# A change to a kernel

A Trainium2 kernel in Tile for eight cores. Each change is traced through the code before it is run; then its result is given, and at the end why.

## The inputs

From the reference program:

~~~python
kernel_name = 'mk_conv_seq_d2_conv_nchw192_914bc8'
~~~

The reference program's inputs, by name, type and shape, before any split over the cores:

~~~text
x: bfloat16 [8, 192, 64, 64]
L0_conv_ln_w: bfloat16 [192]
L0_conv_ln_b: bfloat16 [192]
L0_conv_in_proj_w: bfloat16 [384, 192]
L0_conv_conv_w: bfloat16 [192, 1, 3, 3]
L0_conv_conv_b: bfloat16 [192]
L0_conv_x_proj_w: bfloat16 [4, 20, 192]
L0_conv_dt_proj_w: bfloat16 [4, 192, 12]
L0_conv_dt_proj_b: bfloat16 [4, 192]
L0_conv_A_log: bfloat16 [4, 192, 4]
L0_conv_Ds: bfloat16 [4, 192]
L0_conv_out_norm_w: bfloat16 [192]
L0_conv_out_norm_b: bfloat16 [192]
L0_conv_out_proj_w: bfloat16 [192, 192]
L1_conv_g_w: bfloat16 [96, 192]
L1_conv_g_b: bfloat16 [96]
L1_conv_theta_w: bfloat16 [96, 192]
L1_conv_theta_b: bfloat16 [96]
L1_conv_phi_w: bfloat16 [96, 192]
L1_conv_phi_b: bfloat16 [96]
L1_conv_W_w: bfloat16 [192, 96]
L1_conv_W_b: bfloat16 [192]
~~~

## The kernel

This version passes the check below. Parts that the changes do not touch are left out, as marked.

~~~python
from contextlib import ExitStack
import ml_dtypes
import numpy as np
from concourse import mybir
from concourse.kernels.custom_comms.mesh import tile_mesh_allgather_device
BF = mybir.dt.bfloat16
F32 = mybir.dt.float32
I32 = mybir.dt.int32
AF = mybir.ActivationFunctionType
OP = mybir.AluOpType
AX = mybir.AxisListType
ET = mybir.EngineType
SLOTS = [0, 2, 1, 3]
S_MAX, S_MIN = 1e36, 1e-25
def input_shard_spec():
    return {"x": (("core_a", "core_b", "hbm"), None, None, None)}
def _consts():
    c = {}
    c["ident"] = np.eye(128)
    c["ones"] = np.ones((128, 256)) / 192.0
    rep = np.zeros((128, 4, 128))
    for s in range(4):
        for n in range(4):
            for d in range(32):
                rep[32 * s + d, s, 32 * n + d] = 1
    c["rep"] = rep.reshape(128, 512)
    ssum = np.zeros((128, 32))
    for n in range(4):
# ... lines 29 to 39 left out
    c["blk"] = blk
    ua = np.zeros((128, 4, 64))
    for j in range(4):
        for s in range(2):
            for d in range(32):
                ua[32 * j + d, j, 32 * s + d] = 1
    c["ua"] = ua.reshape(128, 256)
    ub = np.zeros((128, 2, 2, 64))
    for h in range(2):
# ... lines 49 to 54 left out
def kernel(tc, ins, outs):
# ... lines 56 to 58 left out
    W = {
# ... lines 60 to 63 left out
    mm = nc.tensor.matmul
    top = ExitStack()
    P = top.enter_context(tc.sbuf_pool(name="pers", bufs=1))
    PS = top.enter_context(tc.psum_pool(name="psb", bufs=3))
    PSY = top.enter_context(tc.psum_pool(name="psy", bufs=2))
    def big():
        return PS.tile([128, 1024], F32, name="big")
    cs_ = _consts()
    call = np.concatenate([cs_[k] for k in cs_], axis=1).astype(bf)
    ctile = P.tile([128, call.shape[1]], BF, name="consts")
    C = {}
# ... lines 75 to 79 left out
    ones = C["ones"].rearrange("p (s m) -> p s m", s=2)
    rep = C["rep"].rearrange("p (k m) -> p k m", k=4)
    selbc = C["selbc"].rearrange("p (k m) -> p k m", k=4)
    ua = C["ua"].rearrange("p (k m) -> p k m", k=4)
    ub = C["ub"].rearrange("p (h j m) -> p h j m", h=2, j=2)
    uA = P.tile([128, 4096], BF, name="uA")
    uB = P.tile([128, 2048], BF, name="uB")
    xdbl = P.tile([128, 4096], BF, name="xdbl")
    zdram = nc.dram_tensor("zscratch", [6, 128, 1024], BF)
    wx = P.tile([128, 2, 128], BF, name="wx")
    wth = P.tile([128, 2, 96], BF, name="wth")
    wph = P.tile([128, 2, 96], BF, name="wph")
    wg = P.tile([128, 2, 96], BF, name="wg")
    wwT = P.tile([128, 192], BF, name="wwT")
    wdt = P.tile([128, 6, 4, 32], BF, name="wdt")
    V1 = P.tile([128, 56], F32, name="V1")
    Aneg = P.tile([128, 24], F32, name="Aneg")
    VA = P.tile([128, 2, 8], F32, name="VA")
    VAb = P.tile([128, 2, 8], BF, name="VAb")
    V3 = P.tile([96, 2], F32, name="V3")
    V3b = P.tile([96, 2], BF, name="V3b")
    eps = P.tile([128, 1], F32, name="eps")
    rbias = P.tile([128, 2], F32, name="rbias")
    ibias = P.tile([128, 2], F32, name="ibias")
    zbias = P.tile([128, 6], F32, name="zbias")
    dsum = P.tile([128, 2], F32, name="dsum")
    wow = P.tile([128, 6, 192], BF, name="wow")
    wob = P.tile([128, 6, 192], BF, name="wob")
    dselA = P.tile([128, 128], BF, name="dselA")
    dselB = P.tile([128, 2, 64], BF, name="dselB")
    def full_mm(os_, w, cs, rAs, rB, hs=(0, 1)):
        for o, rA in zip(os_, rAs):
            mm(o, w[:, 0, cs], rA, start=True, stop=False)
        for o, h in zip(os_, hs):
            hr = slice(64 * h, 64 * h + 64)
            mm(o, w[hr, 1, cs], rB[hr, :], start=False, stop=True)
    def halves(p):
        return [p[:, 0:512], p[:, 512:1024]]
    ysball = P.tile([128, 6144], BF, name="ysball")
    ysb = [ysball[:, 1024 * j : 1024 * j + 1024] for j in range(6)]
    xhA = [ysball[:, 2048 + 1024 * i : 3072 + 1024 * i].rearrange("p (h l) -> p h l", h=2) for i in range(4)]
    xhB_ = P.tile([128, 2048], BF, name="xhB")
    xhB = [xhB_[:, 512 * i : 512 * i + 512] for i in range(4)]
    win = P.tile([128, 2, 384], BF, name="win")
    xdram = nc.dram_tensor("xscratch", [4, 8, 4096], BF)
    QB = top.enter_context(tc.sbuf_pool(name="bc", bufs=1))
    Bs = [QB.tile([128, 4096], BF, name=f"B{s}") for s in range(4)]
    Cs = [QB.tile([128, 4096], BF, name=f"C{s}") for s in range(4)]
    QD = top.enter_context(tc.sbuf_pool(name="dt", bufs=2))
    top_manual = ExitStack()
    top_manual.enter_context(tc.manual_schedule(engines={ET.PE, ET.Activation, ET.DVE, ET.Pool, ET.SP}))
    xdV = Bs[2]
    uAV = uA[:].rearrange("p (h w) -> p w h", h=64)
    uBV = uB[:].rearrange("p (h w) -> p w h", h=32)
    def order(flat, vert, s, c):
        return flat[:, 512 * c : 512 * c + 512] if s < 2 else vert[:, 8 * c : 8 * c + 8, :]
    def xd(s, c):
        return order(xdbl, xdbl[:].rearrange("p (h w) -> p w h", h=64), s, c)
    def bc_pe(s, w, c2, copy):
        p = big()
        for e in range(2):
            mm(p[:, 512 * e : 512 * e + 512], selbc[:, 2 * s + w, :], xd(s, 2 * c2 + e), start=True, stop=True)
        copy((Bs, Cs)[w][s][:, 1024 * c2 : 1024 * c2 + 1024], p[:])
    with tc.sbuf_pool(name="pre1", bufs=1) as Q1, tc.sbuf_pool(name="pre", bufs=2) as Q:
        xA, xB, warm = Bs[1], Cs[1][:, 0:2048], Cs[1][:, 2048:2560]
        diag = Cs[2][:, 0:2304].rearrange("p (a t m) -> p a t m", a=2, t=9)
        t_in = [Bs[3][:, 256 * m : 256 * m + 256] for m in range(3)]
        t_q = [Bs[3][:, 768 + 256 * m : 1024 + 256 * m] for m in range(3)]
        winr = Bs[3][:, 1536:2304].rearrange("p (s m) -> p s m", s=2)
        t_w = Bs[3][:, 2304:2496].rearrange("p (s m) -> p s m", s=2)
        t_or = Bs[3][:, 2496:2880].rearrange("p (s m) -> p s m", s=2)
        S3 = Bs[3][0:2, 2880:2976]
        wzrep = Cs[3][:, 0:1536].rearrange("p (s j q d) -> p s j q d", s=2, j=6, q=4)
        wo_t = [Cs[3][:, 1536 + 768 * a : 2304 + 768 * a].rearrange("p (j q d) -> p j q d", j=6, q=4) for a in range(2)]
        wdup = Cs[3][:, 3072:3328].rearrange("p (s m) -> p s m", s=2)
        wo_r = [t.rearrange("p (j c) -> p j c", j=6) for t in (Cs[3][:, 3328:4096], Bs[3][:, 2976:3744])]
        xAh = xA[:].rearrange("p (h l) -> p h l", h=2)
        xvh = xv[0:128, :].rearrange("p (h l) -> p h l", h=2)
        nc.vector.memset(warm, 0.0)
        nc.vector.memset(eps[:], 1e-5)
        nc.scalar.dma_start(out=ctile[:, 0:384], in_=nc.inline_tensor(call[:, 0:384].copy(), name="cst")[:, :])
        cst = nc.inline_tensor(call[:, 384:].copy(), name="cst2")
        S2 = Q1.tile([8, 256], BF, name="S2")
# ... lines 163 to 175 left out
        cw_r = Q1.tile([128, 2, 9], BF, name="cw_r")
# ... lines 177 to 179 left out
        nc.sync.dma_start(out=cw_r[64:128, 1, :], in_=cw[128:192, :])
        nc.scalar.preload_act_table_set("natural_log_exp_and_others")
        nc.sync.dma_start(out=ctile[:, 384:], in_=cst[:, :])
        t_x = Q1.tile([128, 256], BF, name="t_x")
        t_dt = Q1.tile([128, 2, 4, 32], BF, name="t_dt")
        S1 = Q1.tile([56, 128], BF, name="S1")
        AL = Q1.tile([56, 128], BF, name="AL")
        cwf = Q1.tile([128, 2, 9], F32, name="cwf")
        padA = Q1.tile([128, 66, 66], BF, name="padA")
        padB = Q1.tile([128, 34, 66], BF, name="padB")
        nc.gpsimd.memset(t_x[:], 0.0)
        nc.gpsimd.memset(t_dt[:], 0.0)
        nc.gpsimd.memset(S1[:], 0.0)
        nc.gpsimd.memset(wdt[:], 0.0)
        for t, n in ((padA, 66), (padB, 34)):
            nc.gpsimd.memset(t[:, :, 0:1], 0.0)
# ... lines 196 to 221 left out
        def tr(o, i):
            n = i.shape[0]
            nc.tensor.transpose(o, i, ident[0:n, 0:n])
        def small():
            return PSY.tile([128, 512], F32, name="sm", tag="y")
        def put(t, rows, dst, col, dup=nc.vector.tensor_copy, evac=nc.vector.tensor_copy):
            if dup:
                dup(t[0:rows, 192:256], t[0:rows, 128:192])
            pb = small()[:].bitcast(BF)
            tr(pb[:, 0:rows], t[0:rows, 0:128])
            tr(pb[:, 128 : 128 + rows], t[0:rows, 128:256])
            evac(
                dst[:, :, col : col + rows], pb[:, 0:256].rearrange("p (s m) -> p s m", s=2)[:, :, 0:rows]
            )
        allm = slice(0, 128)
        fill = []
        mub, cA, cB, sA, sB, rsd = {}, {}, {}, {}, {}, {}
        def M(i):
            p = big()
            full_mm(halves(p), ones, allm, [xAh[:, h, 512 * i : 512 * i + 512] for h in range(2)], xB[:, 512 * i : 512 * i + 512])
            mub[i] = Q.tile([128, 2, 512], BF, name="mub")
            nc.scalar.copy(mub[i][:].rearrange("p h c -> p (h c)"), p[:])
        def S(i):
            cA[i] = Q.tile([128, 2, 512], BF, name="cA", bufs=3)
            cB[i] = Q.tile([128, 512], BF, name="cB", bufs=3)
            sA[i] = Q.tile([128, 2, 512], BF, name="sA")
            sB[i] = Q.tile([128, 512], BF, name="sB")
            for h in range(2):
                hr = slice(64 * h, 64 * h + 64)
                nc.vector.tensor_tensor(cB[i][hr, :], xB[hr, 512 * i : 512 * i + 512], mub[i][hr, h, :], OP.subtract)
            nc.gpsimd.tensor_tensor(sB[i][:], cB[i][:], cB[i][:], OP.mult)
            nc.vector.tensor_tensor(cA[i][:], xAh[:, :, 512 * i : 512 * i + 512], mub[i][:], OP.subtract)
            nc.vector.tensor_tensor(sA[i][:], cA[i][:], cA[i][:], OP.mult)
        def V(i):
            p = big()
            full_mm(halves(p), ones, allm, [sA[i][:, 0, :], sA[i][:, 1, :]], sB[i])
            lv = Q.tile([128, 1024], F32, name="lv")
            rsd[i] = Q.tile([128, 2, 512], BF, name="rs")
            nc.scalar.activation(lv[:], p[:], AF.Ln, bias=eps[:])
            nc.scalar.activation(rsd[i][:].rearrange("p h c -> p (h c)"), lv[:], AF.Exp, scale=-0.5)
        def H(i):
            nc.vector.tensor_tensor(xhA[i], cA[i][:], rsd[i][:], OP.mult)
            for h in range(2):
                hr = slice(64 * h, 64 * h + 64)
                nc.vector.tensor_tensor(xhB[i][hr, :], cB[i][hr, :], rsd[i][hr, h, :], OP.mult)
        def I(i):
            pa = big()
            full_mm(halves(pa), win, slice(0, 128), [xhA[i][:, 0, :], xhA[i][:, 1, :]], xhB[i])
            nc.scalar.activation(
                padA[:, 1:65, 1:65].rearrange("p (h r) c -> p h r c", h=2)[:, :, 8 * i : 8 * i + 8, :],
                pa[:].rearrange("p (h r c) -> p h r c", h=2, r=8),
                AF.Identity,
                bias=ibias[:, 0:1],
            )
            pb = small()
# ... lines 277 to 284 left out
        def halo():
            pb = small()
            full_mm([pb[0:64, 0:64]], win, slice(128, 192), [xhA[0][:, 1, 0:64]], xhB[0][:, 0:64], (1,))
            full_mm([pb[64:128, 0:64]], win, slice(128, 192), [xhA[3][:, 0, 448:512]], xhB[3][:, 448:512], (0,))
            nc.vector.tensor_scalar(padB[0:64, 33, 1:65], pb[0:64, 0:64], ibias[0:64, 1:2], None, OP.add)
            nc.vector.tensor_scalar(padB[64:128, 0, 1:65], pb[64:128, 0:64], ibias[64:128, 1:2], None, OP.add)
        def vecs(r):
            nc.vector.tensor_copy(S2[0:r, 192:256], S2[0:r, 128:192])
            pb = small()[:].bitcast(BF)
            tr(pb[:, 0:r], S2[0:r, 0:128])
            tr(pb[:, 8 : 8 + r], S2[0:r, 128:256])
            nc.vector.tensor_copy(VAb[:, :, 0:r], pb[:, 0:16].rearrange("p (a b) -> p a b", a=2)[:, :, 0:r])
            nc.vector.tensor_copy(VA[:, :, 0:r], VAb[:, :, 0:r])
        def w_in(m, eng=nc.vector):
            if m < 2:
                put(t_in[m], 128, winr, 128 * m)
            else:
                put(t_in[m], 128, winr, 128 * m, None, nc.scalar.copy)
            ms = slice(128 * m, 128 * m + 128)
            for s in range(2):
                eng.tensor_scalar(win[:, s, ms], winr[:, s, ms], VA[:, s, 0:1], None, OP.mult)
# ... lines 306 to 318 left out
        def w_zrep():
            t = wzrep
            for s in range(2):
                nc.gpsimd.tensor_copy(
                    t[:, s], winr[:, s, 192:384].rearrange("p (j d) -> p j d", j=6).unsqueeze(2).to_broadcast([128, 6, 4, 32])
                )
        def b_z():
            t = wzrep
            p = small()
            for j in range(6):
                mm(p[:, j : j + 1], t[:, 0, j].rearrange("p q d -> p (q d)"), VAb[:, 0, 1:2], start=j == 0, stop=False, skip_group_check=True)
            for j in range(6):
                mm(p[:, j : j + 1], t[0:64, 1, j].rearrange("p q d -> p (q d)"), VAb[0:64, 1, 1:2], start=False, stop=j == 5, skip_group_check=True)
            nc.scalar.copy(zbias[:], p[:, 0:6])
        def taps(a):
            for t9 in range(9):
                nc.gpsimd.tensor_scalar(diag[:, a, t9, :], ident[:], cwf[:, a, t9 : t9 + 1], None, OP.mult)
        def w_x():
            put(t_x, 128, wx, 0, None, nc.scalar.copy)
        def w_dt():
            pb = small()[:].bitcast(BF)
            tr(pb[:, 0:128], t_dt[:, 0, :, :].rearrange("p k r -> p (k r)"))
            tr(pb[:, 128:192], t_dt[0:64, 1, :, :].rearrange("p k r -> p (k r)"))
            for s, k in enumerate(SLOTS):
                rs = slice(32 * k, 32 * k + 32)
                nc.scalar.copy(wdt[rs, :, s, :], pb[rs, 0:192].rearrange("p (j d) -> p j d", j=6))
        def w_a():
            nc.gpsimd.tensor_copy(
                S1[32:56, :].rearrange("p (n d) -> p n d", n=4), AL[32:56, :].rearrange("p (d n) -> p n d", n=4)
            )
            pb = small()[:].bitcast(BF)
            tr(pb[:, 0:56], S1[:])
            nc.scalar.copy(V1[:], pb[:, 0:56])
            nc.scalar.activation(Aneg[:], V1[:, 32:56], AF.Exp)
            nc.vector.tensor_scalar(Aneg[:], Aneg[:], -1.0, -1.0e36, OP.mult, OP.max)
        def w_vec():
            pb = small()[:].bitcast(BF)
            tr(pb[0:96, 0:2], S3)
            nc.scalar.copy(V3b[:], pb[0:96, 0:2])
            nc.gpsimd.tensor_copy(V3[:], V3b[:])
            pb = small()[:].bitcast(BF)
            tr(pb[0:96, 0:128], t_w[:, 0, :])
            tr(pb[0:96, 128:192], t_w[0:64, 1, :])
            nc.scalar.copy(wwT[0:96, :], pb[0:96, 0:192])
        def w_q(m):
            put(t_q[m], 96, (wth, wph, wg)[m], 0, None, nc.scalar.copy)
        def w_rb():
            for a in range(2):
                p = small()
                if a == 0:
                    mm(p[:, 0:1], wwT[0:96, 0:128], V3b[:, 1:2], start=True, stop=True)
                else:
                    for h in range(2):
                        mm(p[64 * h : 64 * h + 64, 0:1], wwT[0:96, 128:192], V3b[:, 1:2], start=True, stop=True)
                nc.scalar.activation(rbias[:, a : a + 1], p[:, 0:1], AF.Identity, bias=VA[:, a, 3:4])
        def w_d():
            nc.vector.reduce_sum(dsum[:], VA[:, :, 4:8], axis=AX.X)
            nc.gpsimd.tensor_scalar(dselA[:], ident[:], dsum[:, 0:1], None, OP.mult)
            nc.gpsimd.tensor_scalar(dselB[:].rearrange("p h c -> p (h c)"), ident[:], dsum[:, 1:2], None, OP.mult)
        def w_copies():
            for a, rows in ((0, 128), (1, 64)):
                nc.gpsimd.tensor_copy(
                    wo_t[a][0:rows],
                    t_or[0:rows, a, :].rearrange("c (j d) -> c j d", j=6).unsqueeze(2).to_broadcast([rows, 6, 4, 32]),
                )
        def w_out(a):
            rows = (128, 64)[a]
            pb = small()[:].bitcast(BF)
            for j in range(6):
                tr(pb[:, 128 * j : 128 * j + rows], wo_t[a][0:rows, j, :, :].rearrange("c q d -> c (q d)"))
            wo_s = wo_r[a][:, :, 0:rows]
            nc.scalar.copy(wo_s, pb[:, 0:768].rearrange("p (j c) -> p j c", j=6)[:, :, 0:rows])
            for dst, v0 in ((wow, 0), (wob, 6)):
                nc.gpsimd.tensor_tensor(
                    dst[:, :, 128 * a : 128 * a + rows],
                    wo_s,
                    V1[:, v0 : v0 + 6].unsqueeze(2).to_broadcast([128, 6, rows]),
                    OP.mult,
                )
        def conv(a, c2, es=(0, 1)):
            pad, dst = ((padA, uA), (padB, uB))[a]
            p = big()
            for e in es:
                c = 2 * c2 + e
                for t9 in range(9):
                    dy, dx = divmod(t9, 3)
                    mm(
                        p[:, 512 * e : 512 * e + 512],
                        diag[:, a, t9, :],
                        pad[:, 8 * c + dy : 8 * c + dy + 8, dx : dx + 64],
                        start=t9 == 0,
                        stop=t9 == 8,
                    )
                if fill:
                    fill.pop(0)()
            n = 512 * len(es)
            nc.scalar.activation(dst[:, 1024 * c2 : 1024 * c2 + n], p[:, 0:n], AF.Silu, bias=VA[:, a, 2:3])
        def conv_ew(eng, a, r0, nr):
            pad = (padA, padB)[a]
            acc = Q1.tile([128, nr, 64], F32, name=f"acc{a}{r0}")
            for t9 in range(9):
                dy, dx = divmod(t9, 3)
                w, v = cwf[:, a, t9 : t9 + 1], pad[:, r0 + dy : r0 + dy + nr, dx : dx + 64]
                if t9 == 0:
                    eng.tensor_scalar(acc[:], v, w, None, OP.mult)
                else:
                    eng.scalar_tensor_tensor(acc[:], v, w, acc[:], OP.mult, OP.add)
            return acc
        def silu_ew(a, r0, nr, acc):
            dst = (uA, uB)[a]
            nc.scalar.activation(
                dst[:, 64 * r0 : 64 * (r0 + nr)], acc[:].rearrange("p r c -> p (r c)"), AF.Silu, bias=VA[:, a, 2:3]
            )
        def xproj(c2):
            p = big()
            cs = [slice(512 * c, 512 * c + 512) for c in (2 * c2, 2 * c2 + 1)]
            hr = slice(64 * (c2 // 2), 64 * (c2 // 2) + 64)
            for e in range(2):
                mm(p[:, 512 * e : 512 * e + 512], wx[:, 0, :], uA[:, cs[e]], start=True, stop=False)
            for e in range(2):
                c0 = 1024 * (c2 % 2) + 512 * e
                mm(p[:, 512 * e : 512 * e + 512], wx[hr, 1, :], uB[hr, c0 : c0 + 512], start=False, stop=True)
            nc.scalar.copy(xdbl[:, 1024 * c2 : 1024 * c2 + 1024], p[:])
        def col_order(c2):
            nc.vector.tensor_copy(
                xdV[:].rearrange("p (w h) -> p h w", h=64)[:, 16 * c2 : 16 * c2 + 16, :],
                xdbl[:, 1024 * c2 : 1024 * c2 + 1024].rearrange("p (h w) -> p h w", w=64),
            )
        p = big()
        for _ in range(7):
            mm(p[:, 0:512], warm[:, 0:128], warm, start=True, stop=True)
# ... lines 450 to 466 left out
        for t, rows in ((t_x, 128), (t_in[2], 128), (t_q[0], 96), (t_q[1], 96), (t_q[2], 96)):
            nc.gpsimd.tensor_copy(t[0:rows, 192:256], t[0:rows, 128:192])
        H(1)
        V(2)
        S(3)
        taps(0)
        I(1)
        H(2)
        V(3)
        I(2)
        H(3)
        vecs(8)
        w_a()
        I(3)
        halo()
        taps(1)
        w_copies()
        w_d()
        aA = conv_ew(nc.vector, 0, 40, 8)
        aB = conv_ew(nc.vector, 1, 16, 16)
        aA2 = conv_ew(nc.vector, 0, 56, 8)
        fill += [w_x, w_dt]
        conv(0, 0)
        fill += [lambda: w_in(2, nc.gpsimd), w_vec, lambda: (w_zrep(), w_q(0)), lambda: w_q(1), lambda: w_q(2)]
        fill += [lambda: w_out(0), lambda: w_out(1), w_rb, b_z]
        conv(1, 0)
        conv(0, 1)
        silu_ew(0, 40, 8, aA)
        xproj(0)
        conv(0, 2, (0,))
        silu_ew(1, 16, 16, aB)
        xproj(1)
        for w in range(2):
            bc_pe(0, w, 0, nc.vector.tensor_copy)
        conv(0, 3, (0,))
        while fill:
            fill.pop(0)()
        silu_ew(0, 56, 8, aA2)
        nc.scalar.preload_act_table_set("softplus")
        xproj(2)
        xproj(3)
        for w in range(2):
            bc_pe(0, w, 1, nc.vector.tensor_copy)
        for c2 in range(4):
            col_order(c2)
    with tc.sbuf_pool(name="scan", bufs=2) as Q:
        dts, dtus = {}, {}
        units = []
        for j in range(6):
            for s in range(4):
                for n, g in enumerate((1, 0) if s % 2 else (0, 1)):
                    units.append((j, s, g, n))
        NU = len(units)
        def to_dram(ks):
            for k in ks:
                src = xdbl if k % 2 == 0 else xdV
                nc.sync.dma_start(out=xdram[k], in_=src[32 * k + 12 : 32 * k + 20, :])
        def bc(s, w):
            for n in range(4):
                r = 4 * w + n
                nc.sync.dma_start(
                    out=(Bs, Cs)[w][s][32 * n : 32 * n + 32, :], in_=xdram[SLOTS[s], r : r + 1, :].to_broadcast([32, 4096])
                )
        def zgate(j):
            p = big()
            cs = slice(192 + 32 * j, 224 + 32 * j)
            for half in range(2):
                for c in range(2):
                    for q in range(4):
# ... lines 536 to 538 left out
                        if half == 0:
                            mm(o, win[:, 0, cs], xhA[i][:, h, :], start=True, stop=False)
                        else:
                            mm(o, win[hr, 1, cs], xhB[i][hr, :], start=False, stop=True)
            z = Q.tile([128, 1024], BF, name="z", bufs=2)
            nc.scalar.activation(z[:], p[:], AF.Silu, bias=zbias[:, j : j + 1])
            nc.sync.dma_start(out=zdram[j], in_=z[:])
        def soft(j, c2):
            if c2 == 0:
                dts[j] = QD.tile([128, 4096], BF, name="dt")
            p = big()
            for e in range(2):
                c = 2 * c2 + e
                es = slice(512 * e, 512 * e + 512)
                mm(p[0:64, es], wdt[:, j, 0:2, :].rearrange("p s d -> p (s d)"), xd(0, c), start=True, stop=True)
                mm(p[64:128, es], wdt[:, j, 2:4, :].rearrange("p s d -> p (s d)"), xd(2, c), start=True, stop=True)
            nc.scalar.activation(
                dts[j][:, 1024 * c2 : 1024 * c2 + 1024], p[:], AF.Softplus, bias=V1[:, 12 + j : 13 + j]
            )
        def u4(j, c2):
            if c2 == 0:
                dtus[j] = QD.tile([128, 4096], BF, name="dtu")
            p = big()
            for e in range(2):
                c = 2 * c2 + e
                es = slice(512 * e, 512 * e + 512)
                if j < 4:
                    mm(p[0:64, es], ua[:, j, :], order(uA, uAV, 0, c), start=True, stop=True)
                    mm(p[64:128, es], ua[:, j, :], order(uA, uAV, 2, c), start=True, stop=True)
                else:
                    mm(p[0:64, es], ub[:, c // 4, j - 4, :], uB[:, 512 * (c % 4) : 512 * (c % 4) + 512], start=True, stop=True)
                    pv = p[64:128, es].rearrange("p (w h) -> p w h", w=8)
                    for hh in range(2):
                        mm(
                            pv[:, :, 32 * hh : 32 * hh + 32],
                            ub[:, hh, j - 4, :],
                            uBV[:, 8 * c : 8 * c + 8, :],
                            start=hh == 0,
                            stop=hh == 1,
                            skip_group_check=True,
                        )
            nc.scalar.copy(dtus[j][:, 1024 * c2 : 1024 * c2 + 1024], p[:])
        def dtu0(c2):
            if c2 == 0:
                dtus[0] = QD.tile([128, 4096], BF, name="dtu")
            p = big()
            for e in range(2):
                c = 2 * c2 + e
                es = slice(512 * e, 512 * e + 512)
                mm(p[0:64, es], ua[:, 0, :], order(uA, uAV, 0, c), start=True, stop=True)
                mm(p[64:128, es], ua[:, 0, :], order(uA, uAV, 2, c), start=True, stop=True)
            cs = slice(1024 * c2, 1024 * c2 + 1024)
            nc.vector.tensor_tensor(dtus[0][:, cs], p[:], dts[0][:, cs], OP.mult)
        def dtu(j, c2):
            cs = slice(1024 * c2, 1024 * c2 + 1024)
            nc.vector.tensor_tensor(dtus[j][:, cs], dtus[j][:, cs], dts[j][:, cs], OP.mult)
        bt, at, ht, hct, yps = {}, {}, {}, {}, {}
        def load(u):
            j, s, g, n = units[u]
            bt[u] = Q.tile([128, 2048], BF, name="b", bufs=5)
            src = dtus[j][32 * s : 32 * s + 32, 2048 * g : 2048 * g + 2048]
            for m in range(4):
                q = nc.gpsimd if u < 2 and m > 1 else nc.sync
                q.dma_start(out=bt[u][32 * m : 32 * m + 32, :], in_=src)
        def decay(u):
            j, s, g, n = units[u]
            at[u] = Q.tile([128, 2048], F32, name="a", bufs=3)
            for c2 in range(2):
                p = big()
                for e in range(2):
                    l0 = 2048 * g + 1024 * c2 + 512 * e
                    mm(p[:, 512 * e : 512 * e + 512], rep[:, s, :], dts[j][:, l0 : l0 + 512], start=True, stop=True)
                col = 6 * SLOTS[s] + j
                nc.scalar.activation(
                    at[u][:, 1024 * c2 : 1024 * c2 + 1024], p[:], AF.Exp, scale=Aneg[:, col : col + 1]
                )
        def bmul(u, eng=nc.gpsimd):
            j, s, g, n = units[u]
            eng.tensor_tensor(bt[u][:], bt[u][:], Bs[s][:, 2048 * g : 2048 * g + 2048], OP.mult)
        def scan(u):
            j, s, g, n = units[u]
            rev = s % 2 == 1
            ht[u] = Q.tile([128, 2048], BF, name="h", bufs=3)
            st = slice(None, None, -1) if rev else slice(None)
            if n == 0:
                init = 0.0
            else:
                init = ht[u - 1][:, 0:1] if rev else ht[u - 1][:, 2047:2048]
            nc.vector.tensor_tensor_scan(ht[u][:, st], at[u][:, st], bt[u][:, st], init, OP.mult, OP.add)
        def cmul(u):
            j, s, g, n = units[u]
            eng = nc.gpsimd if u % 3 == 1 and u > 6 else nc.vector
            eng.tensor_tensor(bt[u][:], ht[u][:], Cs[s][:, 2048 * g : 2048 * g + 2048], OP.mult)
        def ysum(u):
            j, s, g, n = units[u]
            hc = bt[u]
            if s == 0 and n == 0:
                yps[j] = [PSY.tile([128, 512], F32, name=f"yp{c}", tag="y") for c in range(2)]
                for c in range(2):
                    for q in range(4):
                        l0 = 1024 * q + 512 * c
                        if j < 4:
                            w, r = dselA[:, 32 * j : 32 * j + 32], uA[:, l0 : l0 + 512]
                        else:
                            w = dselB[:, q // 2, 32 * (j - 4) : 32 * (j - 4) + 32]
                            r = uB[:, l0 % 2048 : l0 % 2048 + 512]
                        mm(yps[j][c][32 * q : 32 * q + 32, :], w, r, start=True, stop=False, skip_group_check=True)
            yp = yps[j]
            last = s == 3 and n == 1
            if s < 2:
                for c in range(2):
                    for qq in range(2):
# ... lines 651 to 658 left out
                        )
            else:
                hv = hc[:].rearrange("p (w h) -> p h w", w=32)
                for c in range(2):
# ... lines 663 to 671 left out
                        )
            if last:
                for c in range(2):
                    o = ysb[j][:, 512 * c : 512 * c + 512]
                    if j == 5 and c == 1:
                        nc.vector.tensor_copy(o, yp[c][:])
                    else:
                        nc.scalar.copy(o, yp[c][:])
        extra = {u: [] for u in range(-4, NU + 2)}
        for k in range(3):
            extra[9 + 4 * k] += [lambda k=k: (zgate(2 * k), zgate(2 * k + 1))]
        for j in range(1, 6):
            b0 = 8 * (j - 1)
            extra[b0 + 1] += [lambda j=j: (u4(j, 0), u4(j, 1))]
            extra[b0 + 2] += [lambda j=j: (u4(j, 2), u4(j, 3))]
            extra[b0 + 3] += [lambda j=j: [soft(j, c) for c in range(4)]]
            extra[b0 + 5] += [lambda j=j: (dtu(j, 0), dtu(j, 1))]
            extra[b0 + 6] += [lambda j=j: (dtu(j, 2), dtu(j, 3))]
        extra[0] += [lambda: [bc_pe(0, 1, c2, ac) for c2 in (2, 3)]]
        extra[0] += [lambda: bc(2, 1)]
        extra[1] += [lambda: bc(3, 0)]
        extra[2] += [lambda: bc(3, 1)]
        x1A, x1B = Cs[2], uB
        x1Ah = x1A[:].rearrange("p (h l) -> p h l", h=2)
        th = Bs[3][0:97, :].rearrange("p (i h c) -> p i h c", i=4, h=2)
        ph = uA[0:97, :].rearrange("p (i h c) -> p i h c", i=4, h=2)
        gT = xdbl[:, 0 : 32 * 97].rearrange("p (m o) -> p m o", o=97)
        def A1(h, i):
            return x1A[:, 2048 * h + 512 * i : 2048 * h + 512 * i + 512]
        def B1(i):
            return x1B[:, 512 * i : 512 * i + 512]
        yc = [Cs[0][:, 1024 * j : 1024 * j + 1024] for j in range(4)] + [Bs[1][:, 1024 * j : 1024 * j + 1024] for j in range(2)]
        sq = [Bs[1][:, 2048 + 1024 * j : 3072 + 1024 * j] for j in range(2)] + [
            Cs[1][:, 1024 * j : 1024 * j + 1024] for j in range(4)
        ]
        lv = Bs[2][:, 0:2048].bitcast(F32)
        rs_ = Bs[2][:, 2048:3072]
        mub = Bs[2][:, 3072:4096]
        st = {}
        mus, vars_, pas, pbs = {}, {}, {}, {}
        def reload():
            st["xA"], st["xB"] = dts[4], Bs[0][:, 2048:4096]
            st["zs"] = [dtus[4][:, 1024 * j : 1024 * j + 1024] for j in range(4)]
            st["zs"] += [Bs[0][:, 1024 * j : 1024 * j + 1024] for j in range(2)]
            for j in range(6):
                nc.sync.dma_start(out=st["zs"][j], in_=zdram[j])
            nc.sync.dma_start(out=st["xA"][:], in_=xv[0:128, :])
            for h in range(2):
                nc.sync.dma_start(out=st["xB"][64 * h : 64 * h + 64, :], in_=xv[128:192, 2048 * h : 2048 * h + 2048])
        def shift(i):
            zs = st["zs"]
            c = i % 2
            cs = slice(512 * c, 512 * c + 512)
            hq = [(h, slice(32 * (2 * h + i // 2), 32 * (2 * h + i // 2) + 32)) for h in range(2)]
            xa = st["xA"][:].rearrange("p (h l) -> p h l", h=2)[:, :, 512 * i : 512 * i + 512]
            xb = st["xB"][:, 512 * i : 512 * i + 512]
            p = big()
            for h, qs in hq:
                mm(p[:, 512 * h : 512 * h + 512], ident, xa[:, h, :], start=True, stop=False)
            for j in range(6):
                for h, qs in hq:
                    mm(p[:, 512 * h : 512 * h + 512], wob[qs, j, 0:128], zs[j][qs, cs], start=False, stop=j == 5)
            nc.scalar.copy(xa, p[:].rearrange("p (h l) -> p h l", h=2))
            p = big()
            for h, qs in hq:
                hs = slice(64 * h, 64 * h + 64)
                mm(p[hs, 512 * h : 512 * h + 512], ident[:, hs], xb, start=True, stop=False)
            for j in range(6):
                for h, qs in hq:
                    hs = slice(64 * h, 64 * h + 64)
                    mm(p[hs, 512 * h : 512 * h + 512], wob[qs, j, 128:192], zs[j][qs, cs], start=False, stop=j == 5)
            for h, qs in hq:
                hs = slice(64 * h, 64 * h + 64)
                nc.scalar.copy(xb[hs, :], p[hs, 512 * h : 512 * h + 512])
        def mean(js):
            if js[0] == 0:
                p = big()
                for c in range(2):
                    mus[c] = p[:, 512 * c : 512 * c + 512]
            for c in range(2):
                for j in js:
                    mm(mus[c], C["blk"], ysb[j][:, 512 * c : 512 * c + 512], start=j == 0, stop=j == 5)
            if js[-1] == 5:
                for c in range(2):
                    nc.scalar.copy(mub[:, 512 * c : 512 * c + 512], mus[c])
        def cut(c):
            return slice(512 * c, 512 * c + 512)
        def center(c, act):
            cs = cut(c)
            for j in range(6):
                nc.vector.tensor_tensor(yc[j][:, cs], ysb[j][:, cs], mub[:, cs], OP.subtract)
                if j in act:
                    nc.scalar.activation(sq[j][:, cs], yc[j][:, cs], AF.Square)
                else:
                    nc.vector.tensor_tensor(sq[j][:, cs], yc[j][:, cs], yc[j][:, cs], OP.mult)
        def gate(c, gp):
            for j in range(6):
                eng = nc.gpsimd if j in gp else nc.vector
                eng.tensor_tensor(ysb[j][:, cut(c)], yc[j][:, cut(c)], st["zs"][j][:, cut(c)], OP.mult)
        def var(c):
            cs = cut(c)
            v = PSY.tile([128, 512], F32, name="var", tag="y")
            for j in range(6):
                mm(v[:], C["blk"], sq[j][:, cs], start=j == 0, stop=j == 5)
            nc.scalar.activation(lv[:, cs], v[:], AF.Ln, bias=eps[:])
            nc.scalar.activation(rs_[:, cs], lv[:, cs], AF.Exp, scale=-0.5)
        def scale(c):
            for j in JO:
                nc.vector.tensor_tensor(ysb[j][:, cut(c)], ysb[j][:, cut(c)], rs_[:, cut(c)], OP.mult)
        def tiles(c):
            for i in (c, c + 2):
                for h in range(2):
                    q = 2 * h + i // 2
                    yield i, h, slice(32 * q, 32 * q + 32)
        def startA(c):
            for i in (c, c + 2):
                pas[i] = big()
                for h in range(2):
                    xa = st["xA"][:, 2048 * h + 512 * i : 2048 * h + 512 * i + 512]
                    mm(pas[i][:, 512 * h : 512 * h + 512], ident, xa, start=True, stop=False)
        def startB(c):
            p = big()
            for n, i in enumerate((c, c + 2)):
                pbs[i] = p[:, 512 * n : 512 * n + 512]
                for h in range(2):
                    hs = slice(64 * h, 64 * h + 64)
                    xb = st["xB"][:, 512 * i : 512 * i + 512]
                    mm(pbs[i][hs, :], ident[:, hs], xb, start=True, stop=False, skip_group_check=True)
        def projA(c, w, src, stop):
            for j in JO:
                for i, h, qs in tiles(c):
                    o = pas[i][:, 512 * h : 512 * h + 512]
                    mm(o, w[qs, j, 0:128], src[j][qs, cut(c)], start=False, stop=stop and j == 2)
        def projB(c, w, src, stop):
            for j in JO:
                for i, h, qs in tiles(c):
                    o = pbs[i][64 * h : 64 * h + 64, :]
                    mm(o, w[qs, j, 128:192], src[j][qs, cut(c)], start=False, stop=stop and j == 2, skip_group_check=True)
        JO = (3, 4, 5, 0, 1, 2)
        def residA(c):
            for n, i in enumerate((c, c + 2)):
                o, p = x1Ah[:, :, 512 * i : 512 * i + 512], pas[i][:].rearrange("p (h l) -> p h l", h=2)
                if n == 0:
                    nc.scalar.copy(o, p)
                else:
                    nc.vector.tensor_copy(o, p)
        def residB(c):
            nc.vector.tensor_copy(B1(c), pbs[c])
            nc.scalar.copy(B1(c + 2), pbs[c + 2])
        def heads(i):
            p, p2 = big(), big()
            a = [A1(0, i), A1(1, i)]
            for w, pp in ((wth, p), (wph, p2)):
# ... lines 825 to 832 left out
            g = [PSY.tile([128, 512], F32, name="g", tag="y") for h in range(2)]
            for part in range(2):
                for m in range(4):
                    ms = slice(128 * m, 128 * m + 128)
                    for h in range(2):
                        hr = slice(64 * h, 64 * h + 64)
                        o = g[h][:, 96 * m : 96 * m + 96]
                        if part == 0:
                            mm(o, a[h][:, ms], wg[:, 0, :], start=m == 0, stop=False, skip_group_check=True)
                        else:
                            mm(o, B1(i)[hr, ms], wg[hr, 1, :], start=False, stop=m == 3, skip_group_check=True)
            for h in range(2):
                t0 = 8 * i + 4 * h
                o, p = gT[:, t0 : t0 + 4, 0:96], g[h][:, 0:384].rearrange("p (m o) -> p m o", m=4)
                if h:
                    nc.scalar.copy(o, p)
                else:
                    nc.vector.tensor_copy(o, p)
        extra[41] += [reload, lambda: nc.gpsimd.memset(gT[:, :, 96:97], 1.0)]
        extra[44] += [lambda: nc.scalar.preload_act_table_set("natural_log_exp_and_others")]
        late = {43: [1], 44: [3]}
        dv, ac = nc.vector.tensor_copy, nc.scalar.copy
        for c2 in range(4):
            soft(0, c2)
            dtu0(c2)
            if c2 % 2 == 1:
                load(c2 // 2)
            if c2 == 1:
                to_dram((2, 1, 3))
        load(2)
        bc(1, 1)
        bc(2, 0)
        decay(0)
        bmul(0, nc.vector)
        bc_pe(0, 0, 2, ac)
        bc_pe(0, 0, 3, ac)
        decay(1)
        for c2 in (2, 3, 0, 1):
            bc_pe(1, 0, c2, ac)
        while fill:
            fill.pop(0)()
        for u in range(NU):
            for f in extra[u]:
                f()
            if u + 3 < NU:
                load(u + 3)
            if u + 2 < NU:
                decay(u + 2)
                bmul(u + 2)
            scan(u)
            if u == 0:
                bmul(1, nc.vector)
            cmul(u)
            if u >= 1:
                ysum(u - 1)
            for i in late.get(u, ()):
                shift(i)
            if u == 46:
                mean(range(5))
        ysum(NU - 1)
        mean([5])
        startA(0)
        projA(0, wob, st["zs"], False)
# ... lines 896 to 918 left out
    with tc.sbuf_pool(name="att2", bufs=2) as Q, tc.sbuf_pool(name="att3", bufs=1) as Q1:
        thf, phf = Bs[3][0:97, :], uA[0:97, :]
        sums = Q1.tile([128, 32], F32, name="sums")
        smm = Q1.tile([128, 2], F32, name="smm")
        everys = {}
        def key(n):
            return 8 * (0, 2, 1, 3)[n // 8] + n % 8
        CH = [(256 * c, (0, 1)) for c in range(6)] + [(256 * c, (h,)) for c in (6, 7) for h in range(2)]
        def scores(c, b, kk):
            c0, hs = CH[c]
            w = 256 * len(hs)
            nk = 1024 // w
            p = big()
            for e in range(nk):
                m = key(b * nk + e)
# ... lines 934 to 940 left out
            e_ = Q.tile([128, 1024], BF, name="e", bufs=4)
            nc.scalar.activation(e_[:], p[:], AF.Exp)
            return e_
        def values(yq, c, b, e_):
            ns = 2 * len(CH[c][1])
            nk, w = 8 // ns, 128 * ns
            for e in range(nk):
                n = b * nk + e
                for s in range(ns):
                    mm(
                        yq[:, 128 * s : 128 * s + 97],
                        e_[:, w * e + 128 * s : w * e + 128 * s + 128],
                        gT[:, key(n), :],
                        start=n == 0 and s == 0,
                        stop=n == 31,
                        skip_group_check=True,
                    )
        def norm(c, yq):
# ... lines 959 to 963 left out
            rc = Q.tile([128, 4], F32, name="rc")
            nc.vector.reciprocal(rc[:, 0:ns], sm)
            yn = Q.tile([128, 4, 96], BF, name="yn")
            nc.vector.tensor_tensor(
                yn[:, 0:ns, :], yv[:, :, 0:96], rc[:, 0:ns].unsqueeze(2).to_broadcast([128, ns, 96]), OP.mult
            )
            return yn
        def flip(c, yq, yn):
            ns = 2 * len(CH[c][1])
            yb = yq[:].bitcast(BF)
            for s in range(ns):
                nc.tensor.transpose(yb[0:96, 128 * s : 128 * s + 128], yn[:, s, :], ident[:])
            yt = Q.tile([96, 512], BF, name="yt")
            nc.vector.tensor_copy(yt[:, 0 : 128 * ns], yb[0:96, 0 : 128 * ns])
            return yt
        def outA(c, o, yt, mine):
            c0, hs = CH[c]
            w = 256 * len(hs)
            mm(o[:, 0:w], wwT[0:96, 0:128], yt[:, 0:w], start=True, stop=True)
            nc.vector.scalar_tensor_tensor(
                mine[:, 0:w].rearrange("p (h l) -> p h l", l=256),
                o[:, 0:w].rearrange("p (h l) -> p h l", l=256),
                rbias[:, 0:1],
                x1Ah[:, hs[0] : hs[-1] + 1, c0 : c0 + 256],
                OP.add,
                OP.add,
            )
        def outB(c, o, yt, mine):
            c0, hs = CH[c]
            w = 256 * len(hs)
            for n, h in enumerate(hs):
                mm(o[64 * h : 64 * h + 64, 0:256], wwT[0:96, 128:192], yt[:, 256 * n : 256 * n + 256], start=True, stop=True)
            rs = slice(64 * hs[0], 64 * hs[-1] + 64)
            nc.vector.scalar_tensor_tensor(
                mine[rs, w : w + 256], o[rs, 0:256], rbias[rs, 1:2], x1B[rs, c0 : c0 + 256], OP.add, OP.add
            )
            if len(hs) == 1:
                nc.gpsimd.memset(mine[64 - 64 * hs[0] : 128 - 64 * hs[0], w : w + 256], 0.0)
        def send(c, mine, flagged):
            c0, hs = CH[c]
            w = 256 * len(hs) + 256
            if flagged:
# ... lines 1006 to 1008 left out
                nc.vector.tensor_scalar(mine[:, w + 1 : w + 2], smm[:, 1:2], S_MIN, None, OP.is_lt)
            else:
                nc.vector.memset(mine[:, w : w + 2], 0.0)
            every = Q.tile([128, 8, w + 2], BF, name=f"every{w}")
            everys[c] = every
            tile_mesh_allgather_device(tc, every[:], mine[:, 0 : w + 2], "R p f -> S p R f", replica_groups=[list(range(8))])
            for n, h in enumerate(hs):
                l0 = 2048 * h + c0
                q2 = nc.scalar if c == len(CH) - 1 else nc.sync
                nc.sync.dma_start(
                    out=ov[:, 0:128, l0 : l0 + 256].rearrange("b c l -> c b l"), in_=every[:, :, 256 * n : 256 * n + 256]
# ... lines 1020 to 1024 left out
        def attend(kk, check):
            LAG = 2
# ... lines 1027 to 1029 left out
            with tc.manual_schedule(engines={ET.PE, ET.Activation}):
                for t in range(len(steps) + LAG + 16):
# ... lines 1032 to 1036 left out
                    if 0 <= v < len(steps):
                        c, b = steps[v]
                        if b == 0:
                            yqs[c] = PSY.tile([128, 512], F32, name="yq", tag="y")
                        values(yqs[c], c, b, es.pop(v))
                        if b == 8 * len(CH[c][1]) - 1:
                            late = c >= len(CH) - 2
                            def s1(c=c):
                                st[c] = {"yn": norm(c, yqs[c]), "mine": Q.tile([128, 770], BF, name="mine")}
                            def s2(c=c):
                                st[c]["yt"] = flip(c, yqs[c], st[c]["yn"])
                            def s3(c=c, late=late):
                                st[c]["o"] = big() if late else None
                                outA(c, st[c]["o"][:, 0:512] if late else yqs[c][:], st[c]["yt"], st[c]["mine"])
                            def s4(c=c, late=late):
                                outB(c, st[c]["o"][:, 512:1024] if late else yqs[c][:], st[c]["yt"], st[c]["mine"])
                                send(c, st[c]["mine"], check and c == len(CH) - 1)
# ... lines 1054 to 1056 left out
        fl = Q1.tile([128, 2], BF, name="fl")
        fint = Q1.tile([1, 1], I32, name="fint")
# ... lines 1059 to 1064 left out
        with tc.If(bad > 0):
            nc.gpsimd.memset(ph[96:97, :, :, :], 1.0)
            mx = Q1.tile([128, 32, 4], F32, name="mx")
# ... lines 1068 to 1079 left out
            nm = Q1.tile([128, 32], BF, name="nm")
            mxr = Q1.tile([128, 32], F32, name="mxr")
# ... lines 1082 to 1086 left out
            nmT = Q1.tile([32, 128], BF, name="nmT")
# ... lines 1088 to 1092 left out
~~~

## The check

Each version is built for the chip and then run in the instruction-level simulator with its race detector on. The run must end, and the outputs must be finite and agree with the reference within bounds. A version can fail by a data race, a semaphore race, a deadlock, NaN or inf, wrong values, a read of memory that it has not written, or a refusal by the build. The simulator fills memory that was never written with NaN and refuses most reads of bytes that still belong to an earlier tile. Tile gives a tile its slot at its first write; tiles of one tag take their slots in the order in which the code first writes them, while other ready work may be reordered; a deadlock over slots is found when the kernel is built.

## Change 1, to the kernel above

~~~diff
--- before.py
+++ after.py
@@ -140,7 +140,40 @@
         for e in range(2):
             mm(p[:, 512 * e : 512 * e + 512], selbc[:, 2 * s + w, :], xd(s, 2 * c2 + e), start=True, stop=True)
         copy((Bs, Cs)[w][s][:, 1024 * c2 : 1024 * c2 + 1024], p[:])
-    with tc.sbuf_pool(name="pre1", bufs=1) as Q1, tc.sbuf_pool(name="pre", bufs=2) as Q:
+    dts, dtus = {}, {}
+    ROW, COL = ((0, 0),), ((2, 1),)
+    def soft0(c2, parts=ROW + COL):
+        if 0 not in dts:
+            dts[0] = QD.tile([128, 4096], BF, name="dt")
+        p = big()
+        for e in range(2):
+            for s, b in parts:
+                mm(
+                    p[64 * b : 64 * b + 64, 512 * e : 512 * e + 512],
+                    wdt[:, 0, s : s + 2, :].rearrange("p s d -> p (s d)"),
+                    xd(s, 2 * c2 + e),
+                    start=True,
+                    stop=True,
+                )
+        rs = slice(64 * parts[0][1], 64 * parts[-1][1] + 64)
+        nc.scalar.activation(dts[0][rs, 1024 * c2 : 1024 * c2 + 1024], p[rs, :], AF.Softplus, bias=V1[rs, 12:13])
+    def dtu0(c2, parts=ROW + COL):
+        if 0 not in dtus:
+            dtus[0] = QD.tile([128, 4096], BF, name="dtu")
+        p = big()
+        for e in range(2):
+            for s, b in parts:
+                mm(
+                    p[64 * b : 64 * b + 64, 512 * e : 512 * e + 512],
+                    ua[:, 0, :],
+                    order(uA, uAV, s, 2 * c2 + e),
+                    start=True,
+                    stop=True,
+                )
+        rs = slice(64 * parts[0][1], 64 * parts[-1][1] + 64)
+        cs = slice(1024 * c2, 1024 * c2 + 1024)
+        nc.vector.tensor_tensor(dtus[0][rs, cs], p[rs, :], dts[0][rs, cs], OP.mult)
+    with tc.sbuf_pool(name="pre", bufs=2) as Q, tc.sbuf_pool(name="pre1", bufs=1) as Q1:
         xA, xB, warm = Bs[1], Cs[1][:, 0:2048], Cs[1][:, 2048:2560]
         diag = Cs[2][:, 0:2304].rearrange("p (a t m) -> p a t m", a=2, t=9)
         t_in = [Bs[3][:, 256 * m : 256 * m + 256] for m in range(3)]
@@ -482,35 +515,32 @@
         taps(1)
         w_copies()
         w_d()
+        aB = conv_ew(nc.vector, 1, 16, 16)
         aA = conv_ew(nc.vector, 0, 40, 8)
-        aB = conv_ew(nc.vector, 1, 16, 16)
-        aA2 = conv_ew(nc.vector, 0, 56, 8)
         fill += [w_x, w_dt]
         conv(0, 0)
         fill += [lambda: w_in(2, nc.gpsimd), w_vec, lambda: (w_zrep(), w_q(0)), lambda: w_q(1), lambda: w_q(2)]
         fill += [lambda: w_out(0), lambda: w_out(1), w_rb, b_z]
         conv(1, 0)
         conv(0, 1)
+        xproj(0)
+        silu_ew(1, 16, 16, aB)
+        conv(0, 2, (0,))
+        xproj(1)
+        nc.scalar.preload_act_table_set("softplus")
+        soft0(0, ROW)
+        soft0(1, ROW)
+        bc_pe(0, 0, 0, nc.vector.tensor_copy)
+        bc_pe(0, 0, 1, nc.vector.tensor_copy)
+        dtu0(0, ROW)
+        dtu0(1, ROW)
+        col_order(0)
+        col_order(1)
+        conv(0, 3)
         silu_ew(0, 40, 8, aA)
-        xproj(0)
-        conv(0, 2, (0,))
-        silu_ew(1, 16, 16, aB)
-        xproj(1)
-        for w in range(2):
-            bc_pe(0, w, 0, nc.vector.tensor_copy)
-        conv(0, 3, (0,))
-        while fill:
-            fill.pop(0)()
-        silu_ew(0, 56, 8, aA2)
-        nc.scalar.preload_act_table_set("softplus")
         xproj(2)
         xproj(3)
-        for w in range(2):
-            bc_pe(0, w, 1, nc.vector.tensor_copy)
-        for c2 in range(4):
-            col_order(c2)
     with tc.sbuf_pool(name="scan", bufs=2) as Q:
-        dts, dtus = {}, {}
         units = []
         for j in range(6):
             for s in range(4):
@@ -578,17 +608,6 @@
                             skip_group_check=True,
                         )
             nc.scalar.copy(dtus[j][:, 1024 * c2 : 1024 * c2 + 1024], p[:])
-        def dtu0(c2):
-            if c2 == 0:
-                dtus[0] = QD.tile([128, 4096], BF, name="dtu")
-            p = big()
-            for e in range(2):
-                c = 2 * c2 + e
-                es = slice(512 * e, 512 * e + 512)
-                mm(p[0:64, es], ua[:, 0, :], order(uA, uAV, 0, c), start=True, stop=True)
-                mm(p[64:128, es], ua[:, 0, :], order(uA, uAV, 2, c), start=True, stop=True)
-            cs = slice(1024 * c2, 1024 * c2 + 1024)
-            nc.vector.tensor_tensor(dtus[0][:, cs], p[:], dts[0][:, cs], OP.mult)
         def dtu(j, c2):
             cs = slice(1024 * c2, 1024 * c2 + 1024)
             nc.vector.tensor_tensor(dtus[j][:, cs], dtus[j][:, cs], dts[j][:, cs], OP.mult)
@@ -687,10 +706,12 @@
             extra[b0 + 3] += [lambda j=j: [soft(j, c) for c in range(4)]]
             extra[b0 + 5] += [lambda j=j: (dtu(j, 0), dtu(j, 1))]
             extra[b0 + 6] += [lambda j=j: (dtu(j, 2), dtu(j, 3))]
-        extra[0] += [lambda: [bc_pe(0, 1, c2, ac) for c2 in (2, 3)]]
-        extra[0] += [lambda: bc(2, 1)]
-        extra[1] += [lambda: bc(3, 0)]
-        extra[2] += [lambda: bc(3, 1)]
+        extra[0] += [lambda: [soft0(c2, COL) for c2 in (0, 1)]]
+        extra[0] += [lambda: bc(2, 0), lambda: [bc_pe(1, 0, c2, ac) for c2 in (2, 3)]]
+        extra[1] += [lambda: [bc_pe(0, 1, c2, ac) for c2 in (2, 3)], lambda: bc(2, 1)]
+        extra[1] += [lambda: [bc_pe(1, 0, c2, ac) for c2 in (0, 1)]]
+        extra[2] += [lambda: [dtu0(c2, COL) for c2 in (0, 1)], lambda: bc(3, 0)]
+        extra[3] += [lambda: bc(3, 1)]
         x1A, x1B = Cs[2], uB
         x1Ah = x1A[:].rearrange("p (h l) -> p h l", h=2)
         th = Bs[3][0:97, :].rearrange("p (i h c) -> p i h c", i=4, h=2)
@@ -852,29 +873,34 @@
         extra[44] += [lambda: nc.scalar.preload_act_table_set("natural_log_exp_and_others")]
         late = {43: [1], 44: [3]}
         dv, ac = nc.vector.tensor_copy, nc.scalar.copy
-        for c2 in range(4):
-            soft(0, c2)
-            dtu0(c2)
-            if c2 % 2 == 1:
-                load(c2 // 2)
-            if c2 == 1:
-                to_dram((2, 1, 3))
+        load(0)
+        nc.scalar.preload_act_table_set("softplus")
+        soft0(2)
+        soft0(3)
+        dtu0(2)
+        dtu0(3)
+        load(1)
+        to_dram((2,))
         load(2)
+        col_order(2)
+        col_order(3)
         bc(1, 1)
-        bc(2, 0)
-        decay(0)
-        bmul(0, nc.vector)
-        bc_pe(0, 0, 2, ac)
-        bc_pe(0, 0, 3, ac)
-        decay(1)
-        for c2 in (2, 3, 0, 1):
-            bc_pe(1, 0, c2, ac)
+        to_dram((1, 3))
+        bmul(0)
         while fill:
             fill.pop(0)()
+        decay(0)
+        decay(1)
+        for c2 in (2, 3):
+            bc_pe(0, 0, c2, ac)
+        for c2 in (0, 1):
+            bc_pe(0, 1, c2, ac)
         for u in range(NU):
             for f in extra[u]:
                 f()
-            if u + 3 < NU:
+            if u == 2:
+                load(4)
+            if u + 3 < NU and u != 1:
                 load(u + 3)
             if u + 2 < NU:
                 decay(u + 2)
~~~

### Trace

1. The hunks in order.
   - H1 adds `dts, dtus`, `ROW`, `COL`, `soft0` and `dtu0` before the pre-scan block. They use PSUM tag "big" and QD tags "dt" and "dtu". It also swaps the order of pools "pre" and "pre1".
   - H2 drops `aA2` and reorders the tail of the pre-scan block. Row-order `soft0`/`dtu0` for chunks 0 and 1 move there, `conv(0, 3)` becomes a full conv, and the `while fill` flush is removed.
   - H3 deletes the old `dts, dtus` line and the old `dtu0`.
   - H4 rewrites `extra[0..3]`. Column-order `soft0` goes in trip 0 and column-order `dtu0` in trip 2.
   - H5 rewrites the scan prologue and moves `load(4)` from trip 1 to trip 2.

2. H1, legality. `soft0(c2, ROW)` writes `p[0:64, ...]` of a [128,1024] F32 tile, which is two banks with 512 columns per matmul. The activation reads `p[0:64, :]` with bias `V1[0:64, 12:13]` and writes `dts[0][0:64, ...]`. All start partitions are 0. For COL those of `p`, `V1` and `dts[0]` are 64. ScalarE and VectorE may read PSUM, and the `tensor_tensor` has one PSUM input, so the operands are legal. The unwritten half of `p` is not read, because `p[rs, :]` matches `parts`.

3. H1, pools. "pre" and "pre1" swap, and `acc056` (8·64·4 = 2048 bytes) goes away. No new SBUF tile appears, as "dt" and "dtu" already had two slots each in QD. Nothing grows here.

4. H2, is every row of uA and uB still written? In uA, `conv(0,0)` gives rows 0–15, `conv(0,1)` 16–31, `conv(0,2,(0,))` 32–39, `silu_ew(0,40,8)` 40–47 and `conv(0,3)` 48–63. In uB, `conv(1,0)` gives rows 0–15 and `silu_ew(1,16,16)` 16–31. `xproj(1)` reads uB columns 1024:2048, and `silu_ew(1, 16, 16, aB)` stands before it. `xproj(2)` follows `silu_ew(0, 40, 8, aA)`. Coverage is complete.

5. H2, is `wdt` ready for `soft0(0, ROW)`? The fill pops run as follows: `conv(0,0)` takes w_x and w_dt; `conv(1,0)` takes w_in(2) and w_vec; `conv(0,1)` takes the w_zrep/w_q(0) pair and w_q(1); `conv(0,2)` takes w_q(2); `conv(0,3)` takes w_out(0) and w_out(1). `wdt` is written in the first group. `V1` comes from `w_a()`, earlier still. `w_rb` and `b_z` are left over.

6. Are `w_rb` and `b_z` harmed by running in the scan block? They read `wwT`, `V3b`, `VA`, `VAb` and `wzrep = Cs[3][:, 0:1536]`. `Cs[3]` is next overwritten by `bc(3, 1)`, now in `extra[3]`. The prologue's `while fill` precedes it, and `zbias` is first needed by `zgate` in trip 9. They are safe.

7. H2, do the row-order calls read only finished data? `xd(0, c)` for c = 0..3 reads `xdbl[:, 0:2048]`, written by `xproj(0)` and `xproj(1)`. `dtu0(0|1, ROW)` reads uA flat columns 0:2048, also complete. The vertical view of `xdbl` needs all four chunks, and COL runs only after `xproj(3)`.

8. State of `dts[0]` when the pre-scan block ends: partitions 0:64 × columns 0:2048 are written. In the prologue `soft0(2)` and `soft0(3)` use both parts, giving partitions 0:128 × columns 2048:4096. Partitions 64:128 × columns 0:2048 are written only by `lambda: [soft0(c2, COL) for c2 in (0, 1)]` in `extra[0]`, inside the loop. `dtus[0]` has the same hole until `extra[2]`.

9. Does a `dtus[0]` reader meet its hole? `load(0)` reads rows 0:32, columns 0:2048. `load(1)` reads rows 0:32, columns 2048:4096. `load(2)` is unit (s=1, g=1), rows 32:64, columns 2048:4096. `load(3)` in trip 0 reads rows 32:64, columns 0:2048. All are filled. `load(4)` (s=2, g=0) reads rows 64:96, columns 0:2048, and it is held until after `extra[2]` by `if u == 2: load(4)`. The hole in `dtus[0]` is avoided because the source is sliced to 32 partitions.

10. Does a `dts[0]` reader meet its hole? `decay(0)` runs in the prologue, before the loop. Unit 0 is j=0, s=0, g=0, n=0, so l0 = 0, 512, 1024, 1536. Its matmul is `mm(..., rep[:, s, :], dts[j][:, l0 : l0 + 512], ...)`. The moving operand is all 128 partitions, not 32. Thus partitions 64:128 of columns 0:2048 are streamed while still unwritten. `decay` is not in the diff.

11. Do the zero weights hide it? `rep[32*s + d, s, 32*n + d] = 1` leaves rows 64:128 zero for s=0. The Trainium skill says a matmul computes `lhsT.T @ rhs`, each output summing over every contraction row. The unwritten bytes are NaN in the simulator, and 0 × NaN is NaN, so every output of the 128 × 512 block becomes NaN. The weights do not mask it.

12. Could `soft0(·, COL)` come first in time? It is traced after `decay(0)`, so Tile sees a write following a read and orders it afterwards. Nothing makes the earlier read depend on a later write. Could those bytes hold older finite data? `dts[0]` is the first "dt" tile, in pool QD, which was opened before the pre-scan pools and lives alongside them, so no earlier tile is printed as owner of its slot.

13. Propagation: `nc.scalar.activation(at[u]..., AF.Exp, scale=Aneg...)` turns NaN into NaN in `at[0]` for both c2 chunks. `scan(0)` multiplies state by `at[0]`; the NaN enters `ht[0]`, then unit 1 through `init = ht[u - 1][:, 2047:2048]`, then `cmul` and `ysum`.

14. Remaining H4/H5 places.
   - `bmul(0)` reads `Bs[0][:, 0:2048]`, filled by two `bc_pe` calls in the pre-scan block. `bmul(1)` uses columns 2048:4096, filled in the prologue.
   - `bmul(2)` in trip 0 reads `Bs[1][:, 2048:4096]` after `extra[0]`; `bmul(3)` follows `extra[1]`.
   - `cmul(0)` has `Cs[0][:, 0:2048]` from the prologue, and `cmul(1)` has the rest from `extra[1]`.
   - `bc(2, 0)` overwrites `Bs[2]` (= `xdV`) after `to_dram((1, 3))`, which follows `col_order(2)` and `col_order(3)`.
   - `decay(1)` reads columns 2048:4096, fully written. `decay(2)` and later follow `extra[0]`.

15. Deadlock check: "b" has five slots, and units 0..3 are loaded before `load(4)`. "a" has three, with `decay(0)`, `decay(1)` and `decay(2)` first written ahead of `scan(0)`. Moving `load(4)` later keeps unit order. No cycle appears. Omitted bodies (`_consts` in part, `zgate`, `ysum`, `shift`) do not alter step 10.

16. Weighing: one fault, on every schedule. `decay(0)` contracts over partitions 64:128 of `dts[0]` columns 0:2048 before column-order `soft0` fills them. The cause is a read of unwritten bytes. Since the simulator fills such bytes with NaN and the refusal concerns bytes of earlier tiles, the expected first symptom is NaN in the decay PSUM and `at[0]`. The forecast is a NaN failure, with G as the near alternative name for it.

Verdict before the run: it produces NaN or inf (chance of passing: 4 in 100).

### Result

The version read memory that it had not written, or went out of bounds.

~~~text
concourse.bass_interp.WorkerFailure: Worker process crashed during simulation: 1 (exit code 1), 2 (exit code 1), 3 (exit code 1), 4 (exit code 1), 5 (exit code 1), 6 (exit code 1), 7 (exit code 1), 8 (exit code 1)
Worker 1 raised RuntimeError: Attempt to read data for sbuf tensor dt_608 (id: 81) accessed memory that's partially uninitialized
(The other workers' errors are in this exception's `raised`, and on stderr.)
~~~

## Trying a fix

Step 10 found this. Tensor `dt_608` is `dts[0]`, and the "partially uninitialized" read is `decay(0)` contracting partitions 64:128. A repair can keep those rows out of the `s < 2` contraction; moving `soft0(c2, COL)` ahead would undo the postponement.

~~~diff
--- before.py
+++ after.py
@@ -627,5 +627,6 @@
                 for e in range(2):
                     l0 = 2048 * g + 1024 * c2 + 512 * e
-                    mm(p[:, 512 * e : 512 * e + 512], rep[:, s, :], dts[j][:, l0 : l0 + 512], start=True, stop=True)
+                    kr = slice(0, 64 if s < 2 else 128)
+                    mm(p[:, 512 * e : 512 * e + 512], rep[kr, s, :], dts[j][kr, l0 : l0 + 512], start=True, stop=True)
                 col = 6 * SLOTS[s] + j
                 nc.scalar.activation(
~~~

For `s < 2` the nonzero rows of `rep[:, s, :]` lie in 0:64, so the shorter contraction drops only zero terms, and `soft0(c2, ROW)` has written every row it reads. Units with `s >= 2` come after `extra[0]`. No tile or slot count changes, and each bank is still filled by one matmul. The remaining risk is a second fault in the reordered prologue or in left-out lines; the printed order of loads, copies and fills shows none. Chance of passing: 87 in 100.

The patched version passed the check.

The pass bears out step 10: with `kr` limiting the `s < 2` contraction, nothing unwritten is read. It was run in the simulator, not on a chip. The patch cures the fault and gives up no overlap, though only unit 0 needs it. "`soft0(c2, ROW)` has written every row it reads" holds for `decay(0)`; `decay(1)` reads columns that `soft0(2)` and `soft0(3)` wrote. The COL calls could instead precede `decay(0)`, ending their deferral.

## Why change 1 failed

The rule that decides the case comes from the message: an ordinary matmul's SBUF read that touches any unwritten byte is refused, whatever weight those bytes would meet. The kernel before the change has the same matmul over all 128 partitions. There `soft(0, c2)` filled both partition halves for all four `c2` before `decay(0)`.

On a chip, stale finite bytes times zero weights would add nothing, while stale NaN or infinity would spoil the sum. Harm there stays open (not run).

The trace in hindsight. Steps 8 and 10 decided it. The cause is right; the symptom is not. Step 16, "the refusal concerns bytes of earlier tiles" and "the expected first symptom is NaN", misleads: the message refuses the read of never-written bytes itself, with no NaN value reported. Steps 11 and 13 followed NaN into `at[0]` and `ht[0]`, which the run never reached. The check lists a read of unwritten memory as a failure of its own, beside NaN, and that is the failure that came; the verdict named the other one.

The result settles step 12's doubt: the bytes were indeed unwritten. The pass of the patched version agrees with steps 6, 9, 14 and 15 in the simulator. One detail of step 15 is false: it counts `shift` among the omitted bodies, but `shift` is printed in full; nothing rests on it. Step 1 also misplaces one line: `dts, dtus = {}, {}` is deleted in the second hunk, H2, and H3 deletes only the old `dtu0`; nothing rests on that either.

To carry over. When a change defers writing some partitions of a tile, check every reader's full partition range, including matmul operands whose rows meet zero weights: a zero weight does not make an unwritten row unread.
